# A change to a kernel

A Trainium2 kernel in raw Bass. Each change is traced through the code before it is run; then its result is given, and at the end why.

## The inputs

The reference program's inputs, by name, type and shape:

~~~text
x: float32 [32, 128, 128]
ctx_1024: float32 [32, 77, 128]
L0_xattn_Wq: float32 [128, 128]
L0_xattn_bq: float32 [128]
L0_xattn_Wk: float32 [128, 128]
L0_xattn_bk: float32 [128]
L0_xattn_Wv: float32 [128, 128]
L0_xattn_bv: float32 [128]
L0_xattn_Wo: float32 [128, 128]
L0_xattn_bo: float32 [128]
L0_ffn_Wg: float32 [8, 128]
L0_ffn_W1: float32 [8, 256, 128]
L0_ffn_b1: float32 [8, 256]
L0_ffn_W2: float32 [8, 256, 128]
L0_ffn_b2: float32 [8, 256]
L0_ffn_W3: float32 [8, 128, 256]
L0_ffn_b3: float32 [8, 128]
L1_xattn_Wq: float32 [128, 128]
L1_xattn_bq: float32 [128]
L1_xattn_Wk: float32 [128, 128]
L1_xattn_bk: float32 [128]
L1_xattn_Wv: float32 [128, 128]
L1_xattn_bv: float32 [128]
L1_xattn_Wp: float32 [128, 128]
L1_xattn_bp: float32 [128]
L1_ffn_rW: float32 [128, 8]
L1_ffn_rb: float32 [8]
L1_ffn_W1: float32 [8, 128, 512]
L1_ffn_b1: float32 [8, 512]
L1_ffn_W2: float32 [8, 512, 128]
L1_ffn_b2: float32 [8, 128]
L1_ffn_sW1: float32 [2, 128, 512]
L1_ffn_sb1: float32 [2, 512]
L1_ffn_sW2: float32 [2, 512, 128]
L1_ffn_sb2: float32 [2, 128]
~~~

## The kernel

This version passes the check below. Parts that the changes do not touch are left out, as marked.

~~~python
import numpy as np
import concourse.bass as bass
from concourse import mybir
from contextlib import ExitStack
F32 = mybir.dt.float32
F32R = mybir.dt.float32r
BF16 = mybir.dt.bfloat16
F16 = mybir.dt.float16
I32 = mybir.dt.int32
ALU = mybir.AluOpType
ACT = mybir.ActivationFunctionType
AX = mybir.AxisListType
P = 128
NT = 32
NK = 77
H = 16
DH = P // H
HG = 4
NG = H // HG
E = 8
TOPK = 2
NSH = 2
NPAIR = NT * TOPK
NR = NPAIR + E
F0, F1 = 256, 512
UP = 512
# ... lines 27 to 30 left out
BC = UP + P
QUAD = 4
ZR = 4
SCALE = float(1.0 / np.sqrt(np.float32(DH)))
EPS = 1e-5
BIG = 3.0e38
K_ID = 0
K_TRI = K_ID + P
K_PAIR = K_TRI + P
K_SAME = K_PAIR + P
K_BD = K_SAME + P
K_H16 = K_BD + P
K_H4 = K_H16 + H
K_REV = K_H4 + HG
K_LT = K_REV + E
K_LE = K_LT + E * E
K_TILE = K_LE + E * E
K_N = K_TILE + NR
# ... lines 49 to 65 left out
class Tile:
    def __init__(self, j, off, step=2):
        self.n = step * j + off
        self.half = step // 2 * j + off // 2
        self.par = off % 2
        self.j, self.off, self.step = j, off, step
    def __add__(self, k):
        return Tile(self.j, self.off + k, self.step)
def sweep(eng, n, ahead, behind, body, step=2):
    first = behind + 2
    first += (1 - first) % step
    last = n - ahead
    last -= (last - first) % step
    for u in range(-ahead, first):
        body(Tile(0, u), lambda k: 0 <= u + k < n)
    with eng.Fori(first // step, last // step) as j:
        for off in range(1, step + 1):
            body(Tile(j, off, step), lambda k: True)
    for u in range(last, n + behind):
        body(Tile(0, u), lambda k: 0 <= u + k < n)
def after(eng, sem, count):
    if isinstance(count, int) and count <= 0:
        return
    eng.wait_ge(sem, count)
def apart(eng, sem):
    eng.sem_inc(sem, 1)
def build(nc, a, out):
    ctx = ExitStack()
    with ctx:
        sems = {}
        def S(name):
            if name not in sems:
                sems[name] = ctx.enter_context(nc.semaphore(name))
            return sems[name]
        def sb(name, shape, dt=F32):
            return ctx.enter_context(nc.sbuf_tensor(name, shape, dt))
        x_sb = sb("x_sb", [P, NT, P])
        xn_sb = sb("xn_sb", [P, NT, P])
# ... lines 104 to 120 left out
        half_neg = sb("half_neg", [P, 1])
# ... lines 122 to 124 left out
        meanv = [[sb(f"meanv{w}{i}", [P, 2]) for i in range(2)] for w in range(2)]
        vareps = [[sb(f"vareps{w}{i}", [P, 1]) for i in range(2)] for w in range(2)]
        rstd = [[sb(f"rstd{w}{i}", [P, 1]) for i in range(2)] for w in range(2)]
        xn = [sb(f"xn{i}", [P, P]) for i in range(2)]
        xnT = [sb(f"xnT{i}", [P, P]) for i in range(2)]
        xe = [sb(f"xe{i}", [P, P]) for i in range(2)]
# ... lines 131 to 134 left out
        def lent(rows, cols_):
            at = taken[0]
            taken[0] += cols_
            assert taken[0] <= NT * (P + H)
            return kvm_all[0:rows, at:at + cols_]
# ... lines 140 to 164 left out
        def kvm(t):
            return kvm_all[:, bass.ds(t.n * (P + H), P + H)]
# ... lines 167 to 193 left out
        e_i = sb("e_i", [1, NR], I32)
# ... lines 195 to 202 left out
        bank = [ctx.enter_context(nc.psum_tensor(f"bank{i}", [P, 512], F32)) for i in range(8)]
        xs_dram = nc.dram_tensor("xs_sorted", (NR * P, P), F32).ap()
        ys_dram = nc.dram_tensor("ys_sorted", (NR * P, P), F32).ap()
        block = ctx.enter_context(nc.Block())
        SWEEPS = [dict(l=0, n=NR, f=F0, shared=None, base=0),
# ... lines 208 to 212 left out
        def by_head(ap):
            return ap.rearrange("p (h d) -> p h d", d=DH)
        def cols(s):
            return W0C if s["l"] == 0 else W1C
        @block.sync
        def _(sp):
            sp.dma_start(cst[:], a["cst"]).then_inc(S("cst_in"), 16)
            sp.dma_start(x_sb[:, 0:2, :], a["x"][0:2].rearrange("b s d -> s b d")).then_inc(S("x_in0"), 16)
            def weights(l, names, router):
                for i, n in enumerate(names):
                    sp.dma_start(wa[:, 4 * l + i, :], a[n]).then_inc(S(f"wa_in{l}"), 16)
                sp.dma_start(wr[:, l, :], a[router]).then_inc(S(f"wa_in{l}"), 16)
            def biases(l, first, names):
                for i, n in enumerate(names):
                    sp.dma_start(bias[:, first + i, :], a[n].partition_broadcast(P)).then_inc(S(f"bias_in{l}"), 16)
# ... lines 228 to 231 left out
            def second_loads():
                sp.dma_start(x_sb[:, 2:NT, :], a["x"][2:NT].rearrange("b s d -> s b d")).then_inc(S("x_in"), 16)
                sp.dma_start(b_st[0:E, :], a["eb0"]).then_inc(S("b_in"), 16)
                sp.dma_start(b_st[E:, :], a["eb1"]).then_inc(S("b_in"), 16)
            def later_loads(part):
                if part == 0:
                    weights(1, ("wq1", "wk1", "wv1", "wp1"), "wr1")
                    biases(1, 2, ("bq1", "bk1", "bv1", "bp1"))
                    sp.dma_start(rb[:], a["rb"].partition_broadcast(P)).then_inc(S("bias_in1"), 16)
                    sp.wait_ge(S("zeros_set"), 1)
                else:
                    for r in range((part - 1) * NR * P // 2, part * NR * P // 2, ZR * P):
                        sp.dma_start(xs_dram[r:r + ZR * P, :].rearrange("(p r) d -> p r d", r=ZR), zeros[:])\
                            .then_inc(S("xs_zeroed"), 16)
            def bias_rows(l, n):
                for i in range(3):
                    sp.dma_start(b_row[i:i + 1, 0:n * BC], b_part[i][l * E:l * E + n, :]).then_inc(S("b_row_in"), 16)
            def context(l, t, done):
                after(sp, S(done), t.n - 1)
                sp.dma_start(ctxT[t.par][:, 0:NK], a["ctxT"][bass.ds(t.n, 1)].rearrange("o d k -> d (o k)"))\
                    .then_inc(S(f"ctx_in{l}{t.par}"), 16)
            def feed(l, wsrc, c):
                def body(u, live):
                    if live(1) and l == 0:
                        t = u + 1
                        context(l, t, "v_done")
                    if live(0):
                        after(sp, S(f"w_split{l}"), u.n - 1)
                        sp.dma_start(w_st[:, u.par, 0:c], wsrc[:, bass.ds(u.n * c, c)])\
                            .then_inc(S(f"w_in{l}{u.par}"), 16)
                    if l == 0 and isinstance(u.n, int) and u.n <= 2:
                        if u.n < 0:
                            second_loads()
                        else:
                            later_loads(u.n)
                sweep(sp, NT, 1, 0, body)
            def rows(s):
                def body(u, live):
                    if live(2):
                        t = u + 2
                        after(sp, S("xT_done"), s["base"] + t.n - 1)
                        sp.dma_start(xr[t.par][:], xs_dram[bass.ds(t.n * P, P), :])\
                            .then_inc(S(f"xr_in{s['l']}{t.par}"), 16)
                    if live(-3):
                        t = u + -3
                        sp.wait_ge(S("y_ready"), s["base"] + t.n + 1)
                        sp.dma_start(ys_dram[bass.ds(t.n * P, P), :], ysb[t.par][:])\
                            .then_inc(S(f"y_out{s['l']}{t.par}"), 16)
                sweep(sp, s["n"], 2, 3, body)
# ... lines 281 to 295 left out
            def store(u, live):
                sp.wait_ge(S("x_final"), u.n + 1)
                sp.dma_start(out[bass.ds(u.n, 1)].rearrange("o s d -> s (o d)"),
                             x_sb[:, bass.ds(u.n, 1), :].rearrange("p o d -> p (o d)")).then_inc(S("stored"), 16)
            sweep(sp, NT, 0, 0, store)
            sp.wait_ge(S("stored"), 16 * NT)
        @block.gpsimd
        def _(pool):
            g = nc.gpsimd
            g.memset(zeros[:], 0.0).then_inc(S("zeros_set"), 1)
            g.memset(half_neg[:], -0.5).then_inc(S("pool_const"), 1)
            for i in range(2):
                g.memset(vpart[i][:, :, 0, DH:DH + 1], 1.0).then_inc(S("pool_const"), 1)
# ... lines 309 to 311 left out
            pool.wait_ge(S("pool_const"), 9)
            pool.wait_ge(S("bias_in0"), 16 * 4)
            pool.wait_ge(S("cst_in"), 16)
            def split_biases(step):
                if step == 0:
                    pool.wait_ge(S("b_in"), 32)
                    g.tensor_copy(b_part[0][:], b_st).then_inc(S("b_split"), 1)
                    return
                pool.wait_ge(S("b_split"), step)
                if step == 1:
                    g.tensor_tensor(b_rest, b_st, b_part[0][:], ALU.subtract).then_inc(S("b_split"), 1)
                elif step == 2:
                    g.tensor_copy(b_part[1][:], b_rest).then_inc(S("b_split"), 1)
                else:
                    g.tensor_tensor(b_part[2][:], b_rest, b_part[1][:], ALU.subtract).then_inc(S("b_split"), 1)
            def inverse_std(tag, w, t):
                pool.wait_ge(S(f"{tag}_var"), t.n + 1)
                apart(pool, S("pool_apart"))
                g.tensor_scalar(vareps[w][t.par][:], meanv[w][t.par][:, 1:2], EPS, None, ALU.add)\
                    .then_inc(S(f"{tag}_eps"), 1)
                pool.wait_ge(S(f"{tag}_eps"), t.n + 1)
                g.tensor_tensor(rstd[w][t.par][:], vareps[w][t.par][:], half_neg[:], ALU.pow)\
                    .then_inc(S(f"{tag}_rstd"), 1)
            def split_weights(l, c, t):
                if l == 0:
                    pool.wait_ge(S(f"w_in{l}{t.par}"), 16 * (t.half + 1))
                    g.tensor_copy(w_r[:, 0, bass.ds(t.n * c, c)], w_st[:, t.par, 0:c]).then_inc(S(f"w_half{l}"), 1)
                pool.wait_ge(S(f"w_half{l}"), t.n + 1)
                g.tensor_tensor(w_r[:, 1, bass.ds(t.n * c, c)], w_st[:, t.par, 0:c],
                                w_r[:, 0, bass.ds(t.n * c, c)].bitcast(F32), ALU.subtract)\
                    .then_inc(S(f"w_split{l}"), 1)
            def residual_bias(l, b, normed, t):
                pool.wait_ge(S(normed), t.n + 1)
                xt = x_sb[:, bass.ds(t.n, 1), :].rearrange("p o d -> p (o d)")
                g.tensor_tensor(xt, xt, bias[:, b, :], ALU.add).then_inc(S(f"x_bias{l}"), 1)
            def attention0(u, live):
                if live(-2):
                    t = u + -2
                    pool.wait_ge(S("o_raw0"), t.n + 1)
                    after(pool, S("ox_done"), t.n - 1)
                    g.tensor_tensor(o[t.par][:], oraw[t.par][:], bias[:, 0, :], ALU.add).then_inc(S("o_ready0"), 1)
                if live(-3):
                    inverse_std("lne0", 1, u + -3)
                if live(1):
                    t = u + 1
                    pool.wait_ge(S("kf_ready"), t.n + 1)
                    after(pool, S("s_done"), NG * (t.n - 1))
                    g.tensor_tensor(kblk[t.par][:], kf[t.par][:].unsqueeze(1).to_broadcast([P, HG, NK]),
                                    cst[:, K_H4:K_REV].unsqueeze(2).to_broadcast([P, HG, NK]), ALU.mult)\
                        .then_inc(S("kblk_ready"), 1)
                if live(0):
                    pool.wait_ge(S("v_rest"), u.n + 1)
                    after(pool, S("pv_done"), NG * (u.n - 1))
                    apart(pool, S("pool_apart"))
                    vr = vrest[u.par][:].rearrange("k (h d) -> k h d", d=DH)
                    g.tensor_copy(vpart[u.par][:, :, 1, 0:DH], vr).then_inc(S("v_part2"), 1)
                    pool.wait_ge(S("v_part2"), u.n + 1)
                    g.tensor_tensor(vpart[u.par][:, :, 2, 0:DH], vr, vpart[u.par][:, :, 1, 0:DH], ALU.subtract)\
                        .then_inc(S("v_ready"), 1)
                if live(2):
                    inverse_std("ln0", 0, u + 2)
                if live(-1):
                    residual_bias(0, 1, "xn_ready0", u + -1)
                if live(0):
                    split_weights(0, C0, u)
                if isinstance(u.n, int) and 1 <= u.n <= 4:
                    split_biases(u.n - 1)
            sweep(pool, NT, 2, 3, attention0)
            def scatter(l):
                pool.wait_ge(S("slots"), l + 1)
                if l == 0:
                    for i in range(2):
                        g.memset(qkv[i][:, 3 * P:3 * P + 1], 1.0).then_inc(S("v_ones"), 1)
                    pool.wait_ge(S("xs_zeroed"), 16 * (NR // ZR))
                for t in range(NT):
                    for c in range(TOPK):
                        g.indirect_dma_start(xs_dram, bass.IndirectOffsetOnAxis(
                            ap=slot_i[:, TOPK * t + c:TOPK * t + c + 1], axis=0), xn_sb[:, t, :], None)\
                            .then_inc(S(f"rows{l}"), 16)
            def gather(l, t):
                after(pool, S(("combined0", "x_final")[l]), t.n - 1)
                if isinstance(t.n, int):
                    cols_ = [slot_i[:, TOPK * t.n + c:TOPK * t.n + c + 1] for c in range(TOPK)]
                    apart(pool, S("pool_apart"))
                    g.tensor_copy(idx[t.par][:], slot_i[:, TOPK * t.n:TOPK * (t.n + 1)]).then_inc(S(f"ga_idx{l}"), 1)\
                        if l == 0 else None
                else:
                    g.tensor_copy(idx[t.par][:], slot_i[:, bass.ds(TOPK * t.n, TOPK)]).then_inc(S(f"ga_idx{l}"), 1)
                    pool.wait_ge(S(f"ga_idx{l}"), t.n + 1)
                    apart(pool, S("pool_apart"))
                    cols_ = [idx[t.par][:, c:c + 1] for c in range(TOPK)]
                for c in range(TOPK):
                    g.indirect_dma_start(yg[t.par][:, c, :], None, ys_dram,
                                         bass.IndirectOffsetOnAxis(ap=cols_[c], axis=0))\
                        .then_inc(S(f"yg_in{l}{t.par}"), 16)
            scatter(0)
# ... lines 408 to 410 left out
            def attention1(u, live):
                if live(4):
                    gather(0, u + 4)
                if live(0):
                    residual_bias(1, 5, "xn_ready1", u)
                if live(3):
                    inverse_std("ln1", 0, u + 3)
                if live(-2):
                    split_weights(1, C1, u + -2)
                if live(-1):
                    inverse_std("lne1", 1, u + -1)
            sweep(pool, NT, 4, 2, attention1)
            scatter(1)
            for p in range(2):
                pool.wait_ge(S(f"y_out1{p}"), 16 * NR // 2)
            for t in range(NT):
                gather(1, Tile(0, t))
        @block.scalar
        def _(act):
            s_ = nc.scalar
            act.wait_ge(S("bias_in0"), 16 * 4)
            act.wait_ge(S("pool_const"), 9)
            def copy_out(dst, src):
                return s_.activation(dst, src, ACT.Copy)
            def attention0(u, live):
                def exps(t, gr):
                    G = NG * t.n + gr
                    src = bank[2 + gr % 2][0:NK, :].rearrange("k (h q) -> k h q", h=HG)
                    act.wait_ge(S("t_done"), G + 1)
                    after(act, S("p_split"), G - NG + 1)
                    s_.activation(pT[gr], src, ACT.Exp, scale=SCALE)
                    after(act, S("pv_done"), G - NG + 1)
                    s_.activation(p_hi[gr][:], src, ACT.Exp, scale=SCALE).then_inc(S("exp_done"), 1)
                if live(-1):
                    exps(u + -1, 2)
                if live(1):
                    t = u + 1
                    act.wait_ge(S("kx_done"), t.n + 1)
                    after(act, S("qT_done"), t.n - 1)
                    copy_out(xnT[t.par][:], bank[4][:, 0:P]).then_inc(S("xnT_ready0"), 1)
                    after(act, S("kblk_ready"), t.n - 1)
                    s_.activation(kf[t.par][:], bank[4][:, P:P + NK], ACT.Identity, bias=qk_col[:, 1:2])\
                        .then_inc(S("kf_ready"), 1)
                if live(0):
                    act.wait_ge(S("v_done"), u.n + 1)
                    after(act, S("pv_done"), NG * (u.n - 1))
                    copy_out(vpart[u.par][:, :, 0, 0:DH], bank[4][0:NK, 2 * P:3 * P].rearrange("k (h d) -> k h d", d=DH))\
                        .then_inc(S("v_part1"), 1)
                if live(-1):
                    exps(u + -1, 3)
                if live(-2) or live(-4):
                    w = u + -2
                    c = slice(0 if live(-2) else P, 2 * P if live(-4) else P)
                    act.wait_ge(S("ox_done"), w.n + 1)
                    after(act, S("pl_done"), w.n - 1)
                    copy_out(oxT[w.par][:, c], bank[7][:, c]).then_inc(S("ox_ready"), 1)
                if live(0):
                    exps(u, 0)
                if live(1):
                    t = u + 1
                    act.wait_ge(S("qT_done"), t.n + 1)
                    after(act, S("s_done"), NG * (t.n - 1))
                    for gr in range(NG):
                        r = slice(32 * gr, 32 * gr + 32)
                        last = s_.activation(qz[t.par][r, gr, :], bank[4][r, 3 * P:4 * P], ACT.Identity,
                                             bias=qk_col[r, 0:1])
                    last.then_inc(S("qT_ready"), 1)
                if live(0):
                    exps(u, 1)
            sweep(act, NT, 1, 4, attention0)
            def gate_exp(l):
                act.wait_ge(S("delta"), l + 1)
                s_.activation(exd[:], delta[:], ACT.Exp).then_inc(S("exd"), 1)
            def experts(s):
                b, nf = s["base"], s["f"]
                def body(u, live):
                    if live(-1):
                        t = u + -1
                        act.wait_ge(S("hT_done"), b + t.n + 1)
                        after(act, S("down_done"), b + t.n - 1)
                        copy_out(hTh[t.par][:, 0:nf], bank[2 + t.par][:, 0:nf]).then_inc(S("hTh_ready"), 1)
                    if live(1):
                        t = u + 1
                        act.wait_ge(S("xT_done"), b + t.n + 1)
                        after(act, S("up_done"), b + t.n - 1)
                        copy_out(xh[t.par][:], bank[6][:, 0:P]).then_inc(S("xh_ready"), 1)
                    if live(0):
                        act.wait_ge(S("up_done"), b + u.n + 1)
                        if s["l"] == 0:
                            after(act, S("h_ready"), b + u.n - 1)
                            s_.activation(hs[u.par][:], bank[u.par][:, 0:F0], ACT.Silu).then_inc(S("silu_done"), 1)
                        else:
                            after(act, S("hT_done"), b + u.n - 1)
                            s_.activation(hh[u.par][:], bank[u.par][:], ACT.Gelu).then_inc(S("h_ready"), 1)
                sweep(act, s["n"], 1, 1, body)
            gate_exp(0)
            def context1(u, live):
                act.wait_ge(S("c_sub"), u.n + 1)
                after(act, S("c_soft"), u.n - 1)
                s_.activation(fexp[u.par][:, P:2 * P], fsub[u.par][:, P:2 * P], ACT.Exp).then_inc(S("c_exp"), 1)
            sweep(act, NT, 0, 0, context1)
            experts(SWEEPS[0])
            def attention1(u, live):
                if live(0):
                    act.wait_ge(S("f_sub"), u.n + 1)
                    after(act, S("f_soft"), u.n - 1)
                    s_.activation(fexp[u.par][:, 0:P], fsub[u.par][:, 0:P], ACT.Exp).then_inc(S("f_exp"), 1)
                if live(0):
                    act.wait_ge(S("qsT_done"), u.n + 1)
                    after(act, S("num_done"), u.n - 1)
                    after(act, S("oT_ready1"), u.n - 1)
                    copy_out(qsT[u.par][:], bank[3][:, 0:P]).then_inc(S("qsT_ready"), 1)
                if live(-2):
                    t = u + -2
                    act.wait_ge(S("xeT_done1"), t.n + 1)
                    after(act, S("logit_done1"), t.n - 1)
                    copy_out(xeT[t.par], bank[7][:, 0:P]).then_inc(S("xeT_ready1"), 1)
                if live(2):
                    t = u + 2
                    act.wait_ge(S("xnT_done1"), t.n + 1)
                    after(act, S("q1_done"), t.n - 1)
                    copy_out(xnT[t.par][:], bank[0][:, 0:P]).then_inc(S("xnT_ready1"), 1)
                if live(-2):
                    t = u + -2
                    act.wait_ge(S(f"w_in1{t.par}"), 16 * (t.half + 1))
                    act.wait_ge(S("num_done"), t.n + 1)
                    copy_out(w_r[:, 0, bass.ds(t.n * C1, C1)], w_st[:, t.par, 0:C1]).then_inc(S("w_half1"), 1)
            act.wait_ge(S("down_done"), NR)
            sweep(act, NT, 2, 2, attention1)
            gate_exp(1)
            for s in SWEEPS[1:]:
                experts(s)
        @block.vector
        def _(dve):
            v = nc.vector
            dve.wait_ge(S("cst_in"), 16)
# ... lines 547 to 549 left out
            v.memset(ones_b[:], 1.0).then_inc(S("dve_const"), 1)
            v.memset(ones_3[:], 1.0).then_inc(S("dve_const"), 1)
            dve.wait_ge(S("bias_in0"), 16 * 4)
            dve.wait_ge(S("pool_const"), 9)
            def xt(t):
                return x_sb[:, bass.ds(t.n, 1), :].rearrange("p o d -> p (o d)")
            def ln_stats(tag, w, t):
                apart(dve, S("dve_apart"))
                v.bn_stats(stats[w][t.par][:], xt(t)).then_inc(S(f"{tag}_stats"), 1)
                dve.wait_ge(S(f"{tag}_stats"), t.n + 1)
                apart(dve, S("dve_apart"))
                v.bn_aggr(meanv[w][t.par][:], stats[w][t.par][:]).then_inc(S(f"{tag}_var"), 1)
            def ln_apply(tag, w, t, dst):
                dve.wait_ge(S(f"{tag}_rstd"), t.n + 1)
                return v.tensor_scalar(dst, xt(t), meanv[w][t.par][:, 0:1], rstd[w][t.par][:],
                                       ALU.subtract, ALU.mult)
            def expert_input(l, t):
                after(dve, S(f"xeT_done{l}"), t.n - 1)
                ln_apply(f"lne{l}", 1, t, xe[t.par][:]).then_inc(S(f"xe_ready{l}"), 1)
                v.tensor_scalar(xn_sb[:, bass.ds(t.n, 1), :].rearrange("p o d -> p (o d)"), xt(t),
                                meanv[1][t.par][:, 0:1], rstd[1][t.par][:], ALU.subtract, ALU.mult)\
                    .then_inc(S(f"xn_kept{l}"), 1)
            def add_projection(l, bnk, t):
                dve.wait_ge(S(f"proj_done{l}"), t.n + 1)
                dve.wait_ge(S(f"x_bias{l}"), t.n + 1)
                v.tensor_tensor(xt(t), xt(t), bnk, ALU.add).then_inc(S(f"x_added{l}"), 1)
                dve.wait_ge(S(f"x_added{l}"), t.n + 1)
            def attention0(u, live):
                def scores(gr):
                    G = NG * u.n + gr
                    sc = bank[gr % 2][:, 0:HG * NK].rearrange("q (h k) -> q h k", h=HG)
                    dve.wait_ge(S("s_done"), G + 1)
                    v.reduce_max(smax[gr % 2][:], sc, AX.X).then_inc(S("s_max"), 1)
                    dve.wait_ge(S("s_max"), G + 1)
                    after(dve, S("t_done"), G - 1)
                    v.tensor_tensor(sm[gr % 2][:], sc, smax[gr % 2][:].unsqueeze(2).to_broadcast([P, HG, NK]),
                                    ALU.subtract).then_inc(S("s_sub"), 1)
                def split(t, gr):
                    G = NG * t.n + gr
                    dve.wait_ge(S("exp_done"), G + 1)
                    after(dve, S("pv_done"), G - NG + 1)
                    v.tensor_tensor(p_lo[gr][:], pT[gr], p_hi[gr][:], ALU.subtract).then_inc(S("p_split"), 1)
                if live(-2):
                    t = u + -2
# ... lines 594 to 601 left out
                    v.tensor_tensor(oraw[t.par][:].rearrange("q (h d) -> q h d", h=H), ov[:, :, 0:DH],
                                    rden[t.par][:].unsqueeze(2).to_broadcast([P, H, DH]), ALU.mult)\
                        .then_inc(S("o_raw0"), 1)
                if live(0):
# ... lines 606 to 608 left out
                if live(0):
                    dve.wait_ge(S("v_part1"), u.n + 1)
                    after(dve, S("v_ready"), u.n - 1)
                    v.tensor_tensor(vrest[u.par][:].rearrange("k (h d) -> k h d", d=DH),
                                    bank[4][0:NK, 2 * P:3 * P].rearrange("k (h d) -> k h d", d=DH),
                                    vpart[u.par][:, :, 0, 0:DH], ALU.subtract).then_inc(S("v_rest"), 1)
                if live(-3) or live(-5):
                    w = u + -3
                    dve.wait_ge(S("pl_done"), w.n + 1)
                if live(-5):
                    t = u + -5
                    lgt = lg[:, bass.ds(t.n, 1), :].rearrange("p o e -> p (o e)")
                    v.tensor_copy(lgt, bank[7][:, 3 * P:3 * P + E])\
                        .then_inc(S("lg_ready0"), 1)
                    if not live(-3):
                        dve.wait_ge(S("lg_ready0"), t.n + 1)
                if live(-3):
                    t = u + -3
                    dve.wait_ge(S("x_bias0"), t.n + 1)
                    v.tensor_tensor(xt(t), xt(t), bank[7][:, 2 * P:3 * P], ALU.add).then_inc(S("x_added0"), 1)
                    dve.wait_ge(S("x_added0"), t.n + 1)
                    ln_stats("lne0", 1, t)
                if live(0):
                    scores(1)
                if live(-1):
                    split(u + -1, 2)
                if live(2):
                    t = u + 2
                    if isinstance(t.n, int) and t.n == 0:
                        dve.wait_ge(S("x_in0"), 16)
                    if isinstance(t.n, int) and t.n == 2:
                        dve.wait_ge(S("x_in"), 16)
                    ln_stats("ln0", 0, t)
                if live(0):
                    scores(2)
                if live(-1):
                    split(u + -1, 3)
                if live(-3):
                    t = u + -3
                    after(dve, S("ox_done"), t.n + 1)
                    ln_apply("lne0", 1, t, xe[t.par][:]).then_inc(S("xe_ready0"), 1)
                    v.tensor_scalar(xn_sb[:, bass.ds(t.n, 1), :].rearrange("p o d -> p (o d)"), xt(t),
                                    meanv[1][t.par][:, 0:1], rstd[1][t.par][:], ALU.subtract, ALU.mult)\
                        .then_inc(S("xn_kept0"), 1)
                if live(0):
                    scores(3)
                    split(u, 0)
                if live(2):
                    t = u + 2
                    after(dve, S("kx_done"), t.n - 1)
                    ln_apply("ln0", 0, t, xn[t.par][:]).then_inc(S("xn_ready0"), 1)
            sweep(dve, NT, 2, 5, attention0)
            def route(l):
                count = [0]
                link_sem = S(f"route{l}")
                def link(ins):
                    count[0] += 1
                    ins.then_inc(link_sem, 1)
                    dve.wait_ge(link_sem, count[0])
                def over_e(ap):
                    return ap.unsqueeze(2).to_broadcast([P, NT, E])
                rev = cst[:, K_REV:K_LT].unsqueeze(1).to_broadcast([P, NT, E])
                dve.wait_ge(S(f"lg_ready{l}"), NT)
                src = lg
                for c in range(TOPK):
                    link(v.reduce_max(top[:, c, :], src[:], AX.X))
                    link(v.tensor_tensor(eqs[:], src[:], over_e(top[:, c, :]), ALU.is_equal))
                    link(v.tensor_tensor(eqs[:], eqs[:], rev, ALU.mult))
                    link(v.reduce_max(first[:, c, :], eqs[:], AX.X))
                    link(v.tensor_tensor(oh[:, :, c, :], rev, over_e(first[:, c, :]), ALU.is_equal))
                    if c == 0:
                        link(v.tensor_scalar(eqs[:], oh[:, :, 0, :], -BIG, None, ALU.mult))
                        link(v.tensor_tensor(lg2[:], eqs[:], lg[:], ALU.add))
                        src = lg2
                v.tensor_tensor(delta[:], top[:, 1, :], top[:, 0, :], ALU.subtract).then_inc(S("delta"), 1)
                dve.wait_ge(S("colsum"), l + 1)
                link(v.tensor_copy(csum[:], bank[7][:, 0:4].unsqueeze(2).to_broadcast([P, 4, P])))
                v.tensor_copy(ones_b[:], ones_b[:]).then_inc(S("csum"), 1)
                dve.wait_ge(S("counts"), l + 1)
                link(v.tensor_scalar(cnt[:], bank[7][:, 16:16 + E], float(P - 1), None, ALU.add))
                link(v.tensor_copy(cnt_i[:], cnt[:]))
                link(v.tensor_single_scalar(til_i[:], cnt_i[:], 7, ALU.arith_shift_right))
                link(v.tensor_copy(til[:], til_i[:]))
                tb = til[:].unsqueeze(1).to_broadcast([P, E, E])
                for i, (k, dst) in enumerate(((K_LT, t_start), (K_LE, t_end))):
                    link(v.tensor_tensor(tmp64[:, i], tb, cst[:, k:k + E * E].rearrange("p (a b) -> p a b", a=E),
                                         ALU.mult))
                    link(v.reduce_sum(dst[:], tmp64[:, i], AX.X))
                link(v.tensor_scalar(row0[:], t_start[:], float(P), None, ALU.mult))
                link(v.tensor_tensor(posn[:], bank[5][:].rearrange("p (c e) -> p c e", e=E),
                                     row0[:].unsqueeze(1).to_broadcast([P, NPAIR, E]), ALU.add))
                link(v.tensor_tensor(posn[:], posn[:], oh[:].rearrange("p t c e -> p (t c) e"), ALU.mult))
                link(v.reduce_sum(slot[:], posn[:], AX.X))
                v.tensor_copy(slot_i[:], slot[:]).then_inc(S("slots"), 1)
                link(v.tensor_tensor(ecmp[:], t_end[0:1, :].unsqueeze(1).to_broadcast([1, NR, E]),
                                     cst[0:1, K_TILE:K_TILE + NR].unsqueeze(2).to_broadcast([1, NR, E]), ALU.is_le))
                link(v.reduce_sum(eacc[:], ecmp[:], AX.X))
                link(v.tensor_scalar(eacc[:], eacc[:], float(E - 1), None, ALU.min))
                v.tensor_copy(e_i[:], eacc[:]).then_inc(S("emap"), 1)
                dve.wait_ge(S("exd"), l + 1)
                link(v.tensor_scalar(wsum[:], exd[:], 1.0, None, ALU.add))
                link(v.reciprocal(gate[:, :, 0], wsum[:]))
                link(v.tensor_tensor(gate[:, :, 1], exd[:], gate[:, :, 0], ALU.mult))
            def experts(s):
                b, nf = s["base"], s["f"]
                def body(u, live):
                    if live(-1):
                        t = u + -1
                        dve.wait_ge(S("hTh_ready"), b + t.n + 1)
                        v.tensor_tensor(hTl[t.par][:, 0:nf], bank[2 + t.par][:, 0:nf], hTh[t.par][:, 0:nf].bitcast(F32),
                                        ALU.subtract).then_inc(S("hTl_ready"), 1)
                    if live(1):
                        t = u + 1
                        dve.wait_ge(S("xh_ready"), b + t.n + 1)
                        v.tensor_tensor(xl[t.par][:], bank[6][:, 0:P], xh[t.par][:].bitcast(F32), ALU.subtract)\
                            .then_inc(S("xl_ready"), 1)
                    if live(0) and s["l"] == 0:
                        dve.wait_ge(S("silu_done"), b + u.n + 1)
                        after(dve, S("hT_done"), b + u.n - 1)
                        v.tensor_tensor(hh[u.par][:, 0:F0], hs[u.par][:], bank[u.par][:, F0:2 * F0], ALU.mult)\
                            .then_inc(S("h_ready"), 1)
                    if live(2) and s["shared"] is not None:
                        t = u + 2
                        after(dve, S("xT_done"), b + t.n - 1)
                        v.tensor_copy(xr[t.par][:], xn_sb[:, bass.ds(t.n, 1), :].rearrange("p o d -> p (o d)"))\
                            .then_inc(S("xr_copied"), 1)
                    if live(-2):
                        t = u + -2
                        dve.wait_ge(S("down_done"), b + t.n + 1)
                        bk = bank[4 + t.par]
                        if s["shared"] is not None:
                            v.scalar_tensor_tensor(xt(t), bk[:, 0:P], 1.0 / NSH, xt(t), ALU.mult, ALU.add)\
                                .then_inc(S("y_half"), 1)
                            dve.wait_ge(S("y_half"), s["shared"] * NT + t.n + 1)
                            v.scalar_tensor_tensor(xt(t), bk[:, P:2 * P], 1.0 / NSH, xt(t), ALU.mult, ALU.add)\
                                .then_inc(S("y_ready"), 1)
                        else:
                            after(dve, S(f"y_out{s['l']}{t.par}"), 16 * t.half)
                            v.reduce_sum(ysb[t.par][:], bk[:, 0:2 * P].rearrange("p (a d) -> p d a", a=2), AX.X)\
                                .then_inc(S("y_ready"), 1)
                    if s["shared"] == 1 and live(-6):
                        dve.wait_ge(S("y_ready"), b + u.n - 6 + 1)
                        combine(1, u + -6, "x_final")
                sweep(dve, s["n"], 2, 6 if s["shared"] == 1 else 2, body)
            def combine(l, t, done):
                dve.wait_ge(S(f"yg_in{l}{t.par}"), 32 * (t.half + 1))
                for c in range(TOPK):
                    v.scalar_tensor_tensor(xt(t), yg[t.par][:, c, :], gate[:, bass.ds(t.n, 1), c], xt(t),
                                           ALU.mult, ALU.add).then_inc(S(f"comb{l}" if c == 0 else done), 1)
                    dve.wait_ge(S(f"comb{l}" if c == 0 else done), t.n + 1)
            route(0)
            def feature_softmax(tag, part, used, t):
                c, h = slice(part * P, (part + 1) * P), slice(part * H, (part + 1) * H)
                dve.wait_ge(S(f"{tag}_exp"), t.n + 1)
                v.reduce_sum(fsum[t.par][:, h], by_head(fexp[t.par][:, c]), AX.X).then_inc(S(f"{tag}_sum"), 1)
                dve.wait_ge(S(f"{tag}_sum"), t.n + 1)
                v.reciprocal(frec[t.par][:, h], fsum[t.par][:, h]).then_inc(S(f"{tag}_rec"), 1)
                dve.wait_ge(S(f"{tag}_rec"), t.n + 1)
                after(dve, S(used), t.n - 1)
                v.tensor_tensor(by_head(fsm[t.par][:, c]), by_head(fexp[t.par][:, c]),
                                frec[t.par][:, h].unsqueeze(2).to_broadcast([P, H, DH]), ALU.mult)\
                    .then_inc(S(f"{tag}_soft"), 1)
            def context1(u, live):
                if live(-2):
                    t = u + -2
                    dve.wait_ge(S("kvp_done"), t.n + 1)
                    v.tensor_tensor(kvm(t)[:, 0:P], bank[2 + t.par][:, 0:P], cst[:, K_BD:K_H16], ALU.mult)\
                        .then_inc(S("kvm_ready"), 1)
                    v.tensor_scalar(kvm(t)[:, P:P + H], cst[:, K_H16:K_H4], bank[2 + t.par][:, P:P + 1], None, ALU.mult)\
                        .then_inc(S("kvm_ready"), 1)
                if live(-1):
                    feature_softmax("c", 1, "kvp_done", u + -1)
                if live(0):
                    dve.wait_ge(S("kc_done"), u.n + 1)
                    after(dve, S("kvp_done"), u.n - 1)
                    v.tensor_tensor(qkv[u.par][:, P:3 * P], bank[u.par][:, 0:2 * P],
                                    bias[:, 3:5, :].rearrange("p i d -> p (i d)"), ALU.add).then_inc(S("c_bias"), 1)
                    dve.wait_ge(S("c_bias"), u.n + 1)
                    k = by_head(qkv[u.par][:, P:2 * P])
                    v.reduce_max(fmax[u.par][:, H:2 * H], k, AX.X).then_inc(S("c_max"), 1)
                    dve.wait_ge(S("c_max"), u.n + 1)
                    after(dve, S("c_exp"), u.n - 1)
                    v.tensor_tensor(by_head(fsub[u.par][:, P:2 * P]), k,
                                    fmax[u.par][:, H:2 * H].unsqueeze(2).to_broadcast([P, H, DH]), ALU.subtract)\
                        .then_inc(S("c_sub"), 1)
            dve.wait_ge(S("bias_in1"), 16 * 5)
            sweep(dve, NT, 0, 2, context1)
            experts(SWEEPS[0])
            def attention1(u, live):
                if live(0):
                    feature_softmax("f", 0, "qsT_done", u)
                if live(1):
                    t = u + 1
                    dve.wait_ge(S("q1_done"), t.n + 1)
                    v.tensor_tensor(qkv[t.par][:, 0:P], bank[1][:, 0:P], bias[:, 2, :], ALU.add)\
                        .then_inc(S("f_bias"), 1)
                    dve.wait_ge(S("f_bias"), t.n + 1)
# ... lines 806 to 809 left out
                    v.tensor_tensor(by_head(fsub[t.par][:, 0:P]), by_head(qkv[t.par][:, 0:P]),
                                    fmax[t.par][:, 0:H].unsqueeze(2).to_broadcast([P, H, DH]), ALU.subtract)\
                        .then_inc(S("f_sub"), 1)
                if live(-1):
# ... lines 814 to 818 left out
                    v.tensor_tensor(oraw[t.par][:].rearrange("q (h d) -> q h d", h=H),
                                    bank[4][:, 0:P].rearrange("q (h d) -> q h d", h=H),
                                    rden[t.par][:].unsqueeze(2).to_broadcast([P, H, DH]), ALU.mult)\
                        .then_inc(S("o_raw1"), 1)
                if live(-2):
                    expert_input(1, u + -2)
                if live(-1):
# ... lines 826 to 828 left out
                    after(dve, S("proj_done1"), t.n - 1)
                    v.tensor_tensor(oT[t.par], bank[5][:, 0:P], qsT[t.par][:], ALU.add).then_inc(S("oT_ready1"), 1)
                if live(2):
                    t = u + 2
                    after(dve, S("xnT_done1"), t.n - 1)
                    ln_apply("ln1", 0, t, xn[t.par][:]).then_inc(S("xn_ready1"), 1)
                if live(3):
                    t = u + 3
                    combine(0, t, "combined0")
                    ln_stats("ln1", 0, t)
                if live(-2):
                    t = u + -2
                    dve.wait_ge(S("logit_done1"), t.n + 1)
                    v.tensor_tensor(lg[:, bass.ds(t.n, 1), :].rearrange("p o e -> p (o e)"), bank[7][:, 2 * P:2 * P + E],
                                    rb[:], ALU.add).then_inc(S("lg_ready1"), 1)
                if live(-1):
                    t = u + -1
                    add_projection(1, bank[6][:, 0:P], t)
                    ln_stats("lne1", 1, t)
            sweep(dve, NT, 3, 2, attention1)
            route(1)
            for s in SWEEPS[1:]:
                experts(s)
        @block.tensor
        def _(pe):
            mm = nc.tensor.matmul
            pe.wait_ge(S("cst_in"), 16)
            pe.wait_ge(S("wa_in0"), 16 * 5)
            pe.wait_ge(S("dve_const"), 5)
            def one(out_, l_, r_):
                return mm(out_, l_, r_, start=True, stop=True)
            def turn(out_, in_):
                return nc.tensor.transpose(out_, in_, ident)
            def attention0(u, live):
                def scores(gr):
                    G = NG * u.n + gr
                    if gr == 0:
                        pe.wait_ge(S("qT_ready"), u.n + 1)
                        pe.wait_ge(S("kblk_ready"), u.n + 1)
                    after(pe, S("s_sub"), G - 1)
                    one(bank[gr % 2][:, 0:HG * NK], qz[u.par][:, gr, :],
                        kblk[u.par][:].rearrange("p h k -> p (h k)")).then_inc(S("s_done"), 1)
                def turns(t, gr):
                    G = NG * t.n + gr
                    pe.wait_ge(S("s_sub"), G + 1)
                    after(pe, S("exp_done"), G - 1)
                    for h in range(HG):
                        last = turn(bank[2 + gr % 2][0:NK, h * P:(h + 1) * P], sm[gr % 2][:, h, :])
                    last.then_inc(S("t_done"), 1)
                def values(t, gr):
                    if gr == 0:
                        pe.wait_ge(S("v_ready"), t.n + 1)
                        after(pe, S("o_sum"), t.n - 1)
                    pe.wait_ge(S("p_split"), NG * t.n + gr + 1)
                    for h in range(HG):
                        hd = HG * gr + h
                        w = 3 * (DH + 1)
                        vp = vpart[t.par][:, hd, :, :].rearrange("k c d -> k (c d)")
                        mm(bank[5 + t.par][:, hd * w:(hd + 1) * w], p_hi[gr][:, h, :], vp, start=True, stop=False)
                        last = mm(bank[5 + t.par][:, hd * w:(hd + 1) * w], p_lo[gr][:, h, :], vp, start=False, stop=True)
                    last.then_inc(S("pv_done"), 1)
# ... lines 890 to 911 left out
                if live(-2) or live(-4):
# ... lines 913 to 921 left out
                    if live(-4):
                        t = u + -4
                        pe.wait_ge(S("xe_ready0"), t.n + 1)
                        last = turn(bank[7][:, P:2 * P], xe[t.par][:])
                    last.then_inc(S("ox_done"), 1)
                if live(0):
# ... lines 928 to 952 left out
            def positions(l):
# ... lines 954 to 959 left out
                for c in range(4):
                    for k in range(4):
                        mm(bank[7][:, 16:16 + E], csum[:, k, :], same[:, 0:E], start=(k == 0), stop=(k == 3))\
                            if c == 0 else None
                    o_ = bank[5][:, c * P:(c + 1) * P]
                    mm(o_, tri[:], oh2[:, c * P:(c + 1) * P], start=True, stop=False)
# ... lines 966 to 968 left out
                last.then_inc(S("counts"), 1)
            expert_reg = [pe.alloc_register(f"expert{k}") for k in range(QUAD)]
            def experts(s):
                b, nf, wc = s["base"], s["f"], cols(s)
                nb = nf // P
                def expert(t):
                    if s["shared"] is not None:
                        return E + s["shared"]
                    return pe.snap(expert_reg[t.off % QUAD], min_val=0, max_val=E - 1)
                def body(u, live):
                    if live(-1):
                        t = u + -1
                        pe.wait_ge(S("h_ready"), b + t.n + 1)
                        after(pe, S("hTl_ready"), b + t.n - 1)
                        for c in range(nb):
                            last = turn(bank[2 + t.par][:, c * P:(c + 1) * P], hh[t.par][:, c * P:(c + 1) * P])
                        last.then_inc(S("hT_done"), 1)
                    if live(1):
                        t = u + 1
                        if s["shared"] is not None:
                            pe.wait_ge(S("xr_copied"), s["shared"] * NT + t.n + 1)
                        else:
                            pe.wait_ge(S(f"xr_in{s['l']}{t.par}"), 16 * (t.half + 1))
                        after(pe, S("xl_ready"), b + t.n)
                        turn(bank[6][:, 0:P], xr[t.par][:]).then_inc(S("xT_done"), 1)
                    if live(0):
                        ex = expert(u)
                        pe.wait_ge(S("xl_ready"), b + u.n + 1)
                        after(pe, S("h_ready"), b + u.n - 1)
                        wu = bass.ds(ex * wc, UP)
                        bk = bank[u.par][:]
                        mm(bk, ones_3[:], b_row[:, bass.ds(ex * BC, UP)], start=True, stop=False)
                        mm(bk, xh[u.par][:], w_r[:, 0, wu], start=False, stop=False)
                        mm(bk, xl[u.par][:], w_r[:, 0, wu], start=False, stop=False)
                        mm(bk, xh[u.par][:], w_r[:, 1, wu], start=False, stop=True).then_inc(S("up_done"), 1)
                    if live(1) and s["shared"] is None:
                        pe.reg_load(expert_reg[(u.off + 1) % QUAD], e_i[0:1, bass.ds((u + 1).n, 1)])
                    if live(-2):
                        t = u + -2
                        ex = expert(t)
                        pe.wait_ge(S("hTl_ready"), b + t.n + 1)
                        after(pe, S("y_ready"), b + t.n - 1)
                        bk = bank[4 + t.par][:, 0:2 * P]
                        for c in range(nb):
                            wd = w_r[:, :, bass.ds(ex * wc + UP + c * P, P)]
                            mm(bk, hTh[t.par][:, c * P:(c + 1) * P], wd, start=(c == 0), stop=False)
                            mm(bk, hTl[t.par][:, c * P:(c + 1) * P], wd, start=False, stop=False)
                        last = mm(bk[:, 0:P], ones_3[:], b_row[:, bass.ds(ex * BC + UP, P)], start=False, stop=True)
                        last.then_inc(S("down_done"), 1)
                sweep(pe, s["n"], 1, 2, body, QUAD)
            def context1(u, live):
                if live(1):
                    t = u + 1
                    pe.wait_ge(S(f"ctx_in1{t.par}"), 16 * (t.half + 1))
                    after(pe, S("c_bias"), t.n - 1)
                    one(bank[t.par][:, 0:2 * P], ctxT[t.par][:], wa[:, 5:7, :].rearrange("p i d -> p (i d)"))\
                        .then_inc(S("kc_done"), 1)
                if live(-1):
                    t = u + -1
                    pe.wait_ge(S("c_soft"), t.n + 1)
                    after(pe, S("kvm_ready"), 2 * (t.n - 1))
                    one(bank[2 + t.par][:, 0:P + 1], fsm[t.par][0:NK, P:2 * P], qkv[t.par][0:NK, 2 * P:3 * P + 1])\
                        .then_inc(S("kvp_done"), 1)
            positions(0)
            pe.wait_ge(S("wa_in1"), 16 * 5)
            pe.wait_ge(S("v_ones"), 2)
            sweep(pe, NT, 1, 1, context1)
            pe.wait_ge(S("kvm_ready"), 2 * NT)
# ... lines 1037 to 1040 left out
            def attention1(u, live):
# ... lines 1042 to 1060 left out
                if live(-2):
                    t = u + -2
                    pe.wait_ge(S("xe_ready1"), t.n + 1)
                    after(pe, S("lg_ready1"), t.n)
                    turn(bank[7][:, 0:P], xe[t.par][:]).then_inc(S("xeT_done1"), 1)
                if live(2):
                    t = u + 2
# ... lines 1068 to 1086 left out
def kernel(**inputs):
# ... lines 1088 to 1091 left out
    def rows_first(w):
        return np.moveaxis(w, -2, 0)
    def halves(w):
        e, f, d = w.shape
        return w.reshape(e, f // P, P, d).transpose(2, 0, 1, 3).reshape(P, e, f // P * d)
# ... lines 1097 to 1114 left out
    aps = {k[3:]: nc.dram_tensor(k, v.shape, mybir.dt.from_np(v.dtype), kind="ExternalInput").ap()
           for k, v in arrays.items()}
    out = nc.dram_tensor("out", (NT, P, P), F32, kind="ExternalOutput").ap()
# ... lines 1118 to 1121 left out
~~~

## The check

Each version is built for the chip and then run in the instruction-level simulator with its race detector on. The run must end, and the outputs must be finite and agree with the reference within bounds. A version can fail by a data race, a semaphore race, a deadlock, NaN or inf, wrong values, a read of memory that it has not written, or a refusal by the build. The simulator fills memory that was never written with NaN and refuses most reads of bytes that still belong to an earlier tile. The race detector takes semaphore waits and drains, with what follows from them, as order. Queue order serves between TensorE's matmuls and transposes, except in the row-tile case below; on another engine it does not order a compute instruction's write after an earlier compute instruction's read, whatever the distance. It also counts as data races, when nothing orders them, two engines on one PSUM bank and 32-partition quadrant, reads included; two matmuls from different row tiles of one tiling mode into one bank and quadrant; and two Pool instructions in which different Q7 cores both read or both write the same 16 partitions, the cores being counted from each operand's start partition. A wait on an engine's compute instruction covers its earlier compute instructions. Most reads of SBUF or PSUM bytes last written under another tensor's name are refused, padding included.

## Change 1, to the kernel above

~~~diff
--- before.py
+++ after.py
@@ -327,10 +327,7 @@
             def inverse_std(tag, w, t):
                 pool.wait_ge(S(f"{tag}_var"), t.n + 1)
                 apart(pool, S("pool_apart"))
-                g.tensor_scalar(vareps[w][t.par][:], meanv[w][t.par][:, 1:2], EPS, None, ALU.add)\
-                    .then_inc(S(f"{tag}_eps"), 1)
-                pool.wait_ge(S(f"{tag}_eps"), t.n + 1)
-                g.tensor_tensor(rstd[w][t.par][:], vareps[w][t.par][:], half_neg[:], ALU.pow)\
+                g.tensor_scalar(rstd[w][t.par][:], meanv[w][t.par][:, 1:2], EPS, -0.5, ALU.add, ALU.pow)\
                     .then_inc(S(f"{tag}_rstd"), 1)
             def split_weights(l, c, t):
                 if l == 0:
~~~

### Trace

1. The diff has one hunk, in `inverse_std(tag, w, t)` on Pool.
   - Removed: the `tensor_scalar` that writes `vareps[w][t.par]` and increments `{tag}_eps`, the wait `{tag}_eps >= t.n + 1`, and the `tensor_tensor` with `half_neg` and `ALU.pow`.
   - Added: one `tensor_scalar` that reads `meanv[w][t.par][:, 1:2]`, with immediates EPS and -0.5 and operations add and pow. It writes `rstd[w][t.par]` and increments `{tag}_rstd`.
   - The callers use tags ln0, lne0, ln1 and lne1. No shape, bank or loop bound changes.

2. Arithmetic. The old result was (var + 1e-5) to the power -0.5 through an SBUF intermediate in fp32. The new one is (var + EPS) as op0, then pow with -0.5 as op1. For var = 1.0 both give about 0.999995. A variance of 0 gives 1e-5 to the -0.5, about 316, which is finite. The operand order is data first and scalar second, as in `ALU.subtract, ALU.mult` of `ln_apply`. The values agree up to rounding.

3. Legality. Both tensors are fp32 SBUF `[P, 1]` starting at partition 0, and Pool may access SBUF. `ALU.pow` already ran on Pool, but as `tensor_tensor`. `tensor_scalar` already ran on Pool, but with add alone. Two scalar operations in one `tensor_scalar` appear on DVE. Is pow as a second immediate operation refused on Pool? The Trainium skill does not say, and no printed line answers it. The care taken with a separate `half_neg` tensor leaves this as a real build risk.

4. Who writes the input? DVE runs `bn_aggr(meanv[w][t.par])` and increments `{tag}_var`. Pool keeps `wait_ge({tag}_var, t.n + 1)`. For t=0 the count must be 1, for t=15 it is 16, for t=31 it is 32. The read after write closes at that wait.

5. Can the new write hit `rstd` while DVE still reads the value of t-2? For ln0, DVE performs `ln_apply` for t-2 in body u=t-4, and `bn_aggr` for t in body u=t-2. With t=2, `ln0_var >= 3` follows the reads for t=0. For lne0, the reads of t-2, including the `xn_kept0` instruction, lie one and more bodies before `ln_stats("lne0", 1, t)`. For ln1, `ln_apply` is at live(2) and stats at live(3), so stats(t) comes after apply(t-1). For lne1, `expert_input` of t-1 precedes stats(t) in one body. The `{tag}_var` wait covers those earlier DVE instructions, so no `rstd` race is left.

6. The opposite direction: DVE overwrites `meanv` at t+2 after Pool read it at t. Formerly the `{tag}_rstd` increment came after the `meanv` read through the eps wait. Now the reading instruction itself increments `{tag}_rstd`, and `ln_apply` waits `t.n + 1` before the next overwrite of that parity. For t=0, rstd >= 1 is met before stats(2). This closes directly.

7. Semaphore counts. Each call still increments `{tag}_rstd` once, 32 in total. `{tag}_eps` has no waiter or increment left in the printed lines. `pool_apart` still gets one increment per call, and no printed line waits on it.

8. The removed eps wait also drained earlier Pool instructions, so who leaned on it? `kblk` at t+1 is guarded by `s_done`, whose PE instruction waited for `kblk_ready`. `vpart` is guarded by `pv_done`, behind which PE waited for `v_ready`; for u=2 that is pv_done >= 4. `w_r` slices are distinct, and the split read has its `w_half` wait. `split_biases` waits on `b_split` between its steps.

9. `idx` in `gather(0, t)`: static trips are t=0..8 with no `ga_idx` wait. The copy for t=2 overwrites the copy for t=0 with the same partitions and cores. It still waits `combined0 >= 1`, which follows `yg_in00 >= 32`, but that counts Pool's DMAs, not the first copy or a later compute instruction of Pool. For t=3, combined0 >= 2 comes after DVE's `ln1_rstd >= 1` wait, hence after Pool's idx copy for t=1. The static DMAs read `slot_i`, not `idx`. Only the t=2 write-after-write is left without a wait that covers the earlier copy; no reader is involved. In the loop, from t=9, the `ga_idx` wait is explicit.

10. `x_sb` in `residual_bias` waits on `xn_ready`, and DVE waits on `x_bias`; neither used eps. `half_neg` is still set, so `pool_const` still reaches 9. Waits were only removed, so no new deadlock edge arises.

11. The forecast is a pass. The riskiest new access is the single write of `rstd[w][t.par]`, closed by `pool.wait_ge(S(f"{tag}_var"), t.n + 1)`. First among the residual risks is a build refusal of the chained pow on Pool, then the `idx` overwrite at t=2.

Verdict before the run: it passes the check (chance of passing: 66 in 100).

### Result

The version was refused by the build.

~~~text
AssertionError: tensor_scalar on nc.gpsimd: op0=add and op1=pow must each be one of bypass, add, subtract, mult, max, min, is_equal, is_gt, is_ge, is_le, is_lt, the Pool engine's TENSOR_SCALAR op set (neuron-cc: NCC_IXCG966 "Instruction engine check failed (Pool)"; a bit-vector op pair is a Vector-engine-only form there, NCC_IBIR766). not_equal and the bit-vector ops run on nc.vector.tensor_scalar; divide, pow, mod and abs_max on neither engine's tensor_scalar
  line 376, in _: sweep(pool, NT, 2, 3, attention0)
  line 80, in sweep: body(Tile(0, u), lambda k: 0 <= u + k < n)
  line 369, in attention0: inverse_std("ln0", 0, u + 2)
  line 330, in inverse_std: g.tensor_scalar(rstd[w][t.par][:], meanv[w][t.par][:, 1:2], EPS, -0.5, ALU.add, ALU.pow)\
~~~

## Why change 1 failed

Another version passed the same check. Against the failing version (the hunks that bear on the fault; 9 others are left out):

~~~diff
--- before.py
+++ after.py
@@ -327,7 +327,10 @@
             def inverse_std(tag, w, t):
                 pool.wait_ge(S(f"{tag}_var"), t.n + 1)
                 apart(pool, S("pool_apart"))
-                g.tensor_scalar(rstd[w][t.par][:], meanv[w][t.par][:, 1:2], EPS, -0.5, ALU.add, ALU.pow)\
+                g.tensor_scalar(vareps[w][t.par][:], meanv[w][t.par][:, 1:2], EPS, None, ALU.add)\
+                    .then_inc(S(f"{tag}_eps"), 1)
+                pool.wait_ge(S(f"{tag}_eps"), t.n + 1)
+                g.tensor_tensor(rstd[w][t.par][:], vareps[w][t.par][:], half_neg[:], ALU.pow)\
                     .then_inc(S(f"{tag}_rstd"), 1)
             def split_weights(l, c, t):
                 if l == 0:
~~~

The changed call is `g.tensor_scalar(rstd[w][t.par][:], meanv[w][t.par][:, 1:2], EPS, -0.5, ALU.add, ALU.pow)`, with `g = nc.gpsimd`. The message states the rule: op0 and op1 of a Pool `tensor_scalar` must each be in a fixed set. That set has add, so op0 is allowed; it has no pow, so op1 is not. The message adds that pow runs on neither engine's `tensor_scalar`.

The assertion is raised while the Pool stream is built, at the first call of `inverse_std`. `sweep(pool, NT, 2, 3, attention0)` starts at u = -2. There `live(2)` holds, because u + 2 is 0, and `inverse_std("ln0", 0, u + 2)` is reached. No later call matters.

The hunk shown restores an add alone in `tensor_scalar`, writing `vareps`. It then waits on `{tag}_eps` and runs `g.tensor_tensor(rstd..., vareps..., half_neg[:], ALU.pow)`. The exponent comes from a tensor, so pow leaves the restricted instruction form. This removes the illegal operation pair rather than silencing the check, and the restored wait orders the new read of `vareps` after its write. The passing kernel used this same `tensor_tensor` form.

On a chip. The build refuses this version, so no program exists and nothing reaches a chip.

The trace in hindsight. Step 3 went wrong. It saw that pow had stood only in a `tensor_tensor` and that the Pool `tensor_scalar` had used add alone, called this "a real build risk", and left it open. Step 11 then forecast a pass, treating two legal facts, pow on Pool and two-operation `tensor_scalar` on DVE, as if they combined. The printed code held the clue: a `[P, 1]` tensor `half_neg` filled with -0.5, plus an intermediate, a semaphore and a wait, where an immediate would have done. The operation list itself is in the message and in no skill page.

Step 9 says `combined0 >= 2` comes after DVE's `ln1_rstd >= 1` wait. In DVE's `attention1`, `combine(0, t, "combined0")` for t = 1 stands in the trip u = -2, and `ln_apply("ln1", 0, t, ...)` for t = 0 stands earlier in that trip, so the order holds. Step 9 is wrong, however, in giving the static trips as t=0..8 alone. `sweep(pool, NT, 4, 2, attention1)` ends with u = 27 to 33 outside the loop, so `gather(0, t)` is also static for t = 31. That copy overwrites the `idx` of t = 29, which DMAs of the loop do read; it waits for `combined0 >= 30`, which follows those DMAs. Neither point bears on the refusal. Steps 4 to 8 concern order at run time, which a refused build never reaches.

To carry over. When a change folds two instructions into one `tensor_scalar`, check each operation against the set allowed for that instruction on that engine; pow being accepted in a Pool `tensor_tensor` does not carry over to `tensor_scalar`.
